# A change to a kernel

A Trainium2 kernel in raw Bass. Each change is traced through the code before it is run; then its result is given, and at the end why.

## The inputs

From the reference program:

~~~python
kernel_name = 'mk_macaron_d1_jaxref_r4_7f045b'
~~~

The reference program's inputs, by name, type and shape:

~~~text
L0_attn_hidden: float32 [8, 1024, 256]
L0_attn_Wk: float32 [64, 256]
L0_attn_Wv: float32 [64, 256]
L0_attn_Wq: float32 [64, 256]
L0_attn_Wo: float32 [256, 64]
L0_attn_ckw: float32 [64, 4]
L0_attn_ckb: float32 [64]
L0_attn_cvw: float32 [64, 4]
L0_attn_cvb: float32 [64]
L0_attn_cqw: float32 [64, 4]
L0_attn_cqb: float32 [64]
L0_attn_mW1: float32 [64, 64]
L0_attn_mW2: float32 [64, 64]
L0_attn_aW: float32 [64, 256]
L0_attn_ab: float32 [64]
L0_attn_eW: float32 [64, 256]
L0_attn_eb: float32 [64]
L0_attn_tW: float32 [64, 256]
L0_attn_tb: float32 [64]
L0_attn_norm_g: float32 [256]
L0_attn_gW: float32 [256, 256]
L0_attn_gb: float32 [256]
L0_ffn_gate_w: float32 [256, 8]
L0_ffn_w1: float32 [8, 256, 1024]
L0_ffn_w2: float32 [8, 1024, 256]
~~~

## The kernel

This version passes the check below. Parts that the changes do not touch are left out, as marked.

~~~python
from contextlib import ExitStack
import concourse.bass as bass
from concourse import mybir
F32 = mybir.dt.float32
F32R = mybir.dt.float32r
BF16 = mybir.dt.bfloat16
I32 = mybir.dt.int32
ALU = mybir.AluOpType
ACT = mybir.ActivationFunctionType
AX = mybir.AxisListType
P = 128
B, S, H = 8, 1024, 256
D = 64
CH = 128
NCH = S // CH
# ... lines 16 to 28 left out
TAPS = 4
BW = B * CH
# ... lines 31 to 50 left out
class Router:
# ... lines 52 to 84 left out
    def slots(self, dve, q, lg, last=False):
# ... lines 86 to 89 left out
        if last:
            def chunk(a):
                names = "p (b c) -> p b c" if len(a.shape) == 2 else "p (b c) e -> p b c e"
                return a.rearrange(names, c=NCH)[:, :, NCH - 1:]
# ... lines 94 to 168 left out
    def count_chunks(self, pe, chunks):
        cum, tot = (a.rearrange("p (e b c) -> p e b c", e=E, c=NCH)[:, :, :, chunks] for a in self.counts[0])
        hot = self.onehot.rearrange("p (b c) e -> p e b c", c=NCH)[:, :, :, chunks]
        if chunks.stop == NCH:
            pe.wait_ge(self.onehot_ready, 1)
        self.nc.tensor.matmul(cum, self.t["upper"][:], hot, start=True, stop=True)
        last = self.nc.tensor.matmul(tot, self.t["ones_bf"][:], hot, start=True, stop=True)
        if chunks.stop == NCH:
# ... lines 177 to 197 left out
def route(nc, sems, ctx, ps, t, name, weights, rows_stored):
    router = Router(nc, sems, ctx, ps, t, name, NT, 1)
    with nc.Block() as block:
        @block.sync
        def _(sp):
            for u in Weights.UNITS:
                weights.load(sp, 0, u)
            sp.wait_ge(rows_stored, 16 * NCH)
# ... lines 206 to 216 left out
        def _(pe):
            router.count_chunks(pe, slice(0, NCH - 1))
            router.count_chunks(pe, slice(NCH - 1, NCH))
            router.tabulate(pe, 0)
UP_PIECES, DOWN_PIECES = ([(u, f) for u in ((unit, 0), (unit, 1)) for f in range(KF)] for unit in ("up", "down"))
class Weights:
# ... lines 223 to 236 left out
    def load(self, sp, g, u):
        dram = self.t["w1" if u[0] == "up" else "w2"]
        sp.dma_start(self.raw[u][:], dram[bass.ds(g * 2 + u[1], 1), :, :].rearrange("o (k p) n -> p (o k) n", p=P)
# ... lines 240 to 262 left out
def experts(nc, sems, ctx, ps, t, name, weights, result_dram, x_copy=None, copied=None, later=None, spent=None,
            gathers_made=False):
    def sem(n):
        return sems[n]
# ... lines 267 to 269 left out
    rows, gathered, before = weights.rows, weights.gathered, weights.passes_before * PAIRS
# ... lines 271 to 318 left out
    with nc.Block() as block:
        @block.sync
        def _(sp):
            for s in spent.values() if spent else ():
                sp.sem_clear(s)
            for i in range(PT):
                sp.wait_ge(gathered[i], 16 * (before + 1))
            def units(g, some):
                for u in some:
                    sp.wait_ge(weights.low_done[u], g * KF)
                    if u in DOWN:
                        sp.wait_ge(y_done, PT * (g - 1) + 1)
                    weights.load(sp, g, u)
            units(1, UP)
            if x_copy is not None:
                sp.dma_start(*x_copy).then_inc(copied, 16)
            units(1, DOWN)
            with sp.Fori(2, PAIRS) as g:
                units(g, Weights.UNITS)
            if later:
                for u in UP:
                    sp.wait_ge(weights.low_done[u], PAIRS * KF)
                for dst, src in later.loads:
                    sp.dma_start(dst, src).then_inc(later.loaded, 16)
                sp.wait_ge(scattered, 16 * ST)
                later.load_first(sp)
# ... lines 345 to 712 left out
def first_route(nc, sems, moe, ctx, ps, t, xT_dram, weights, x_copy, x_copied):
    def sem(n):
        return sems[n]
# ... lines 716 to 731 left out
    with nc.Block() as block:
        @block.sync
        def _(sp):
            sp.dma_start(t["gate_w"][:], t["d_gate_w"].rearrange("(k p) e -> p k e", p=P)).then_inc(gate_loaded, 16)
            sp.dma_start(stage[:, 3, :], t["d_mean_w"]).then_inc(gate_loaded, 16)
            for i in range(GROUPS):
                if i >= FLIGHT:
                    sp.wait_ge(made, i - FLIGHT + 1)
                sp.dma_start(xt[i % FLIGHT][:], xT_dram[:, i * GROUP * P:(i + 1) * GROUP * P].rearrange("(k p) n -> p k n", p=P)
                             ).then_inc(loaded[i % FLIGHT], 16)
            for u in Weights.UNITS:
                weights.load(sp, 0, u)
            sp.dma_start(x_copy[0][0], x_copy[1][0]).then_inc(x_copied, 16)
# ... lines 745 to 817 left out
class AttentionInputs:
    def __init__(self, nc, ctx, sems, t, d):
# ... lines 820 to 823 left out
        self.conv_kv, self.conv_vk, self.conv_q = (sb(n, [P, TAPS + 1]) for n in ("conv_kv", "conv_vk", "conv_q"))
# ... lines 825 to 830 left out
        self.lent = [a[:, i * B * CH:(i + 1) * B * CH].rearrange("p (b n) -> p b n", b=B) for a in (stage, gate)
# ... lines 832 to 840 left out
        self.loads = [
            (self.w, d["w_x"].rearrange("(k p) n -> p k n", p=P)), (self.w_o[0:D, :], d["w_o"]), (self.w_o[D:P, :], d["w_o"]),
            (self.conv_kv[:], d["conv_kv"]), (self.conv_vk[:], d["conv_vk"]), (self.conv_q[:], d["conv_q"]),
# ... lines 844 to 846 left out
        for n, own, other in (slice(0, B // 2), slice(0, D), slice(D, P)), (slice(B // 2, B), slice(D, P), slice(0, D)):
            self.loads += [
                (self.state[own, n, 0:D], d["w2T"][:, n, :]), (self.state[own, n, D:2 * D], d["w1T"][:, n, :]),
                (self.state[own, n, 2 * D:3 * D], d["w2T"][:, n, :]), (self.read_w[own, n, 0:D], d["w2T"][:, n, :]),
                (self.read_w[other, n, 0:D], d["minus_i"][:, n, :])]
# ... lines 852 to 864 left out
    def load_first(self, sp):
        x = self.x1.rearrange("(b c t) h -> c t b h", b=B, t=CH)[0:1, :, :, :].rearrange("o t b h -> t (o b) h")
        for n, done in ((slice(0, B // 2), self.x_loaded), (slice(B // 2, B), self.x_loaded_late)):
            sp.dma_start(self.x_norm[:, n, :], x[:, n, :]).then_inc(done, 16)
def memory_attention(nc, sems, moe, ctx, ps, t, x_dram, out_dram, given):
    def sem(n):
        return sems[n]
# ... lines 872 to 875 left out
    HALF = B // 2
    HW = HALF * CH
# ... lines 878 to 883 left out
    UPPER, LOWER = slice(0, D), slice(D, P)
    SIDES = (slice(0, HALF), UPPER, LOWER), (slice(HALF, B), LOWER, UPPER)
    IN_TURN = [(h * HALF + b, SIDES[h][1]) for b in range(HALF) for h in range(2)]
    conv_kv, conv_q, b_ae, b_gt = (given.conv_kv, given.conv_vk), given.conv_q, given.b_ae, given.b_gt
# ... lines 888 to 891 left out
    raw_kv, raw_q = sb("raw_kv", [P, B, TAPS - 1 + CH]), sb("raw_q", [P, B, TAPS - 1 + CH])
    keep, eta = sb("keep", [P, B, CH]), sb("eta", [P, B, CH])
    mom = sb("mom", [P, B, CH])
    sig_ae = mom[:].rearrange("p b n -> p (b n)")
    carry = sb("carry", [P, B, CH])
    theta_log = sb("theta_log", [P, B, D])
    theta_sum = sb("theta_sum", [P, B])
    lead, idents = sb("lead", [P, B, CH]), sb("idents", [P, B, CH])
    Q, QAB = given.lent[0:2]
    KV = given.lent[2:4]
    P1, M, AB = sb("P1", [P, B, CH]), sb("M", [P, B, CH]), sb("AB", [P, B, CH])
# ... lines 903 to 912 left out
    nsum = sb("nsum", [P, 3, B])
    n1, n2, n3, n4, n5, factor = (sb(f"n{i}", [P, B]) for i in range(6))
    hid2, hid2_ab = (sb(n, [P, B, CH]) for n in ("hid2", "hid2_ab"))
    P2 = hid2
    retrieved = sb("retrieved", [P, HALF, CH])
    o_sq = squares[:].rearrange("p a b n -> p (a b n)")[:, 0:HALF * H].rearrange("p (b n) -> p b n", n=H)
    o_sum, o_mean, o_rs = sb("o_sum", [P, B]), sb("o_mean", [P, B]), sb("o_rs", [P, B])
    x2T = given.x2T
    along = sb("along", [P, 2, P])
    unread = sb("unread", [P, 1])
    consts, folded, rounded = sem("consts"), sem("folded"), sem("rounded")
    x_loaded, x_loaded_late = sem("x_loaded"), sem("x_loaded_late")
    stats_done, moments_done, rstd_done, x_normed = sem("stats_done"), sem("moments_done"), sem("rstd_done"), sem("x_normed")
    var_done, n_clipped, powered = sem("var_done"), sem("n_clipped"), sem("powered")
    x_turned, x_turned_copied, x_turned_split = sem("x_turned"), sem("x_turned_copied"), sem("x_turned_split")
    kv_made, kv_copied, q_made, q_copied = sem("kv_made"), sem("kv_copied"), sem("q_made"), sem("q_copied")
    shift_ready = sem("shift_ready")
    kv_conv, q_conv, halo_kv, halo_q = sem("kv_conv"), sem("q_conv"), sem("halo_kv"), sem("halo_q")
    ae_made, ae_sig, rates_made, keep_ready, eta_ready = (sem(n) for n in ("ae_made", "ae_sig", "rates_made", "keep_ready", "eta_ready"))
    mom_ready, carry_ready, m_ready, ab_ready, ends_ready = (sem(n) for n in ("mom_ready", "carry_ready", "m_ready", "ab_ready", "ends_ready"))
    qab_ready, mix_ready = sem("qab_ready"), sem("mix_ready")
    gate_made, gate_read = sem("gate_made"), sem("gate_read")
    t_abs, t_exp, t_ln, t_soft, t_sum, theta_ready = (sem(n) for n in ("t_abs", "t_exp", "t_ln", "t_soft", "t_sum", "theta_ready"))
    k_turned, k_squared, km_ready, knorm_ready = (sem(n) for n in ("k_turned", "k_squared", "km_ready", "knorm_ready"))
    qk_made, p1_ready = sem("qk_made"), sem("p1_ready")
    pre_made, bend_ready, hid_ready, tmp_ready, slope_ready = (sem(n) for n in ("pre_made", "bend_ready", "hid_ready", "tmp_ready", "slope_ready"))
    hid_turned, hid_turned_copied, hid_m_ready = sem("hid_turned"), sem("hid_turned_copied"), sem("hid_m_ready")
# ... lines 940 to 946 stand in the diff
    o_made, o_squared, o_meaned, o_rs_ready, gated_ready = (sem(n) for n in ("o_made", "o_squared", "o_meaned", "o_rs_ready", "gated_ready"))
    res_loaded, x2_ready, x2_stored, x2_turned, x2_turned_copied = (
        sem(n) for n in ("res_loaded", "x2_ready", "x2_stored", "x2_turned", "x2_turned_copied"))
    lg_made, lg_along, lg_turned, lg_read = sem("lg_made"), sem("lg_along"), sem("lg_turned"), sem("lg_read")
# ... lines 951 to 956 stand in the diff
    out_v = out_dram.rearrange("(b c t) h -> c t b h", b=B, t=CH)
    def step_of(a, c):
        return a[bass.ds(c, 1), :, :, :].rearrange("o t b h -> t (o b) h")
    loads = given.loads
    A, BB, C, DD = (ps[:, 2 * i:2 * i + 2, :] for i in range(4))
    def wide(pair):
        return pair.rearrange("p a (b n) -> p (a b) n", n=CH)
    FIRST_GATES = BB, A, DD, BB
    paired = DD[:, 0, :].rearrange("p (s n) -> p s n", n=CH)
    def pair_of(s):
        return [(slice(q * D, (q + 1) * D), s // 2 * HALF + 2 * q + s % 2) for q in range(2)]
    with nc.Block() as block:
        @block.sync
        def _(sp):
            def load_res(c):
# ... lines 972 to 994 stand in the diff
        @block.gpsimd
        def _(pool):
            g = nc.gpsimd
            def query_decay(c, very_first):
                pool.wait_ge(ab_ready, c + 1)
                pool.wait_ge(q_conv, TAPS * c + TAPS)
                if not very_first:
                    pool.wait_ge(pre2_made, c)
                g.tensor_tensor(QAB[:], Q[:], AB[:], ALU.mult).then_inc(qab_ready, 1)
            def mix(c, very_first):
                pool.wait_ge(ab_ready, c + 1)
                if not very_first:
                    pool.wait_ge(state_made, c)
                for n, own, other in SIDES:
                    g.tensor_tensor(MIX[:, n, own], bc(fold[:].unsqueeze(1), [P, HALF, D]),
                                    bc(AB[:, n, CH - 1:CH], [P, HALF, D]), ALU.mult)
                    g.tensor_tensor(MIX[:, n, other], bc((fold_low if own is UPPER else fold_high)[:].unsqueeze(1), [P, HALF, D]),
                                    bc(carry[:, n, CH - 1:CH], [P, HALF, D]), ALU.mult).then_inc(mix_ready, 1)
            def hidden(c, par, first):
                pool.wait_ge(ends_ready, c + 1)
                pool.wait_ge(hid_ready, c + 1)
                if not first:
                    pool.wait_ge(state_made, c)
                g.tensor_tensor(hid_m[:], bc(hid[:].unsqueeze(2), [P, B, 2, D]),
                                bc(ENDS[par][:].unsqueeze(3), [P, B, 2, D]), ALU.mult).then_inc(hid_m_ready, 1)
            def setup():
                for n, own, other in SIDES:
                    g.memset(carry[own, n, :], 0.0)
                    g.memset(state[0][other, n, :], 0.0).then_inc(folded, 1)
# ... lines 1024 to 1050 left out
            def step(c, par, first, last, norm_too=True):
# ... lines 1052 to 1066 left out
                if c + 2 < NCH:
# ... lines 1068 to 1075 left out
            for i in range(NCH // 2 - 2):
                step(i * 2 + 1, 1, False, False)
                step(i * 2 + 2, 0, False, False)
            step(NCH - 3, 1, False, False)
            step(NCH - 2, 0, False, False, norm_too=False)
            step(NCH - 1, 1, False, True, norm_too=False)
        @block.vector
        def _(dve):
            v = nc.vector
            def start():
# ... lines 1086 to 1090 left out
                v.memset(raw_kv[:, :, 0:TAPS - 1], 0.0).then_inc(halo_kv, 1)
                v.memset(raw_q[:, :, 0:TAPS - 1], 0.0).then_inc(halo_q, 1)
# ... lines 1093 to 1112 left out
                dve.wait_ge(x_loaded, 16 * c + 16)
                dve.wait_ge(x_normed, B * c - HALF)
                moments_of(c, range(B))
            def first_stats():
                dve.wait_ge(x_loaded, 16)
                moments_of(0, range(0, HALF))
                dve.wait_ge(x_loaded_late, 16)
                moments_of(0, range(HALF, B))
                dve.wait_ge(rstd_done, 2)
                for b in range(HALF, B):
                    v.tensor_scalar(x_norm[:, b, :], x_norm[:, b, :], moments[:, b, 0:1], rstd[:, b:b + 1], ALU.subtract,
                                    ALU.mult).then_inc(x_normed_late, 1)
            def split_turned(c):
                for h, src in enumerate((A, BB)):
                    dve.wait_ge(x_turned_copied, 2 * c + h + 1)
                    n = slice(h * HW, (h + 1) * HW)
                    v.tensor_tensor(xT_low[:, :, n], src, xT_high[:, :, n].bitcast(F32),
                                    ALU.subtract).then_inc(x_turned_split, 1)
            def tap(c, lane, n):
                y, x, w, done = lane
                j = TAPS - 1 - n
                dve.wait_ge(done, TAPS * c + n)
                if lane[0] is Q:
                    v.scalar_tensor_tensor(y[:], x[:, :, j:j + CH], w[:, j:j + 1], y[:], ALU.mult,
                                           ALU.add).then_inc(done, 1)
                    return
                for (m, _, _), w_m in zip(SIDES, w):
# ... lines 1140 to 1164 stand in the diff
                return a.rearrange("p b n -> p (b n)")
            def momentum_scans(c):
                dve.wait_ge(eta_ready, c + 1)
                dve.wait_ge(folded, 7)
                v.tensor_tensor_scan(run(mom[:]), run(eta[:]), run(idents[:]), 0.0, ALU.mult,
                                     ALU.add).then_inc(mom_ready, 1)
            def carry_scans(c, first):
                if not first:
                    dve.wait_ge(mix_ready, 2 * c)
                for n, _, other in SIDES:
                    last = v.tensor_tensor_scan(run(carry[other, n, :]), run(eta[other, n, :]), run(lead[other, n, :]),
                                                0.0, ALU.mult, ALU.add)
                last.then_inc(carry_ready, 1)
            def memory_scans(c, very_first):
                dve.wait_ge(keep_ready, c + 1)
                dve.wait_ge(mom_ready, c + 1)
                if not very_first:
                    dve.wait_ge(p2_ready, c)
                    dve.wait_ge(p1_ready, c)
                    dve.wait_ge(hid2_ab_ready, c)
                    dve.wait_ge(mix_ready, 2 * c)
                v.tensor_tensor_scan(run(M[:]), run(keep[:]), run(mom[:]), 0.0, ALU.mult, ALU.add).then_inc(m_ready, 1)
            def decay_scans(c, first):
                dve.wait_ge(carry_ready, c + 1)
                if not first:
                    dve.wait_ge(qab_ready, c)
                v.tensor_tensor_scan(run(AB[:]), run(keep[:]), run(carry[:]), 0.0, ALU.mult,
                                     ALU.add).then_inc(ab_ready, 1)
            def ends(c, par, first):
                dve.wait_ge(m_ready, c + 1)
                if not first:
                    dve.wait_ge(hid_m_ready, c - 1)
                for i, (n, _, _) in enumerate(SIDES):
                    v.tensor_copy(ENDS[par][:, n, i:i + 1], M[:, n, CH - 1:CH])
                    last = v.tensor_copy(ENDS[par][:, n, 1 - i:2 - i], mom[:, n, CH - 1:CH])
                last.then_inc(ends_ready, 1)
# ... lines 1201 to 1217 left out
            def keys(c, par, first):
# ... lines 1219 to 1222 left out
                for n, own, _ in SIDES:
                    last = v.tensor_tensor(KM[:, n, :, :], bc(wide(BB)[:, n, own].unsqueeze(2), [P, HALF, 2, D]),
# ... lines 1225 to 1229 left out
            def scores(c):
                dve.wait_ge(qk_made, c + 1)
                v.tensor_tensor(P1[:], wide(A), M[:], ALU.mult).then_inc(p1_ready, 1)
# ... lines 1233 to 1235 left out
                v.scalar_tensor_tensor(slope[:], hid[:], 1.0, bend[:], ALU.subtract, ALU.mult).then_inc(tmp_ready, 1)
                dve.wait_ge(tmp_ready, c + 1)
                v.scalar_tensor_tensor(slope[:], hid[:], 1.0, slope[:], ALU.add, ALU.subtract).then_inc(slope_ready, 1)
            def residual(c):
                dve.wait_ge(res_made, c + 1)
                dve.wait_ge(slope_ready, c + 1)
                v.scalar_tensor_tensor(dpre[:], wide(C)[:, :, D:P], 0.5, slope[:], ALU.mult, ALU.mult).then_inc(dpre_ready, 1)
            def norm_sums(c):
                dve.wait_ge(squared, 3 * c + 3)
                v.tensor_reduce(nsum[:], squares[:], AX.X, ALU.add).then_inc(nsum_ready, 1)
            def norm_products(c, par):
                dve.wait_ge(nsum_ready, c + 1)
                dve.wait_ge(knorm_ready, c + 1)
                v.tensor_tensor(n1[:], nsum[:, 0, :], nsum[:, 1, :], ALU.mult).then_inc(small, 1)
                v.tensor_tensor(n2[:], nsum[:, 2, :], KNORM[par][:], ALU.mult).then_inc(small, 1)
                dve.wait_ge(small, 4 * c + 2)
                v.tensor_tensor(n3[:], n1[:], n2[:], ALU.add).then_inc(small, 1)
                dve.wait_ge(small, 4 * c + 3)
                v.tensor_scalar(n4[:], n3[:], 0.04, EPS * EPS, ALU.mult, ALU.max).then_inc(n_clipped, 1)
            def gradients(c, par):
                dve.wait_ge(powered, c + 1)
                dve.wait_ge(theta_ready, c + 1)
                v.scalar_tensor_tensor(factor[:], n5[:], 1.0, THETA[par][:], ALU.min, ALU.mult).then_inc(small, 1)
                dve.wait_ge(small, 4 * c + 4)
                v.tensor_tensor(grad_w1[:], dpre[:], bc(factor[:].unsqueeze(2), [P, B, D]),
                                ALU.mult).then_inc(grad_w1_ready, 1)
                v.tensor_tensor(grad_w2[:], wide(C)[:, :, 0:D], bc(factor[:].unsqueeze(2), [P, B, D]),
# ... lines 1263 to 1269 stand in the diff
                dve.wait_ge(hid2_ab_ready, c + 1)
                v.tensor_tensor(P2[:], wide(DD), M[:], ALU.mult).then_inc(p2_ready, 1)
            def output_mean(c, h):
                n = slice(h * HALF, (h + 1) * HALF)
                dve.wait_ge(o_squared, B * c + HALF * (h + 1))
                v.tensor_scalar(o_mean[:, n], o_sum[:, n], 1.0 / H, EPS, ALU.mult, ALU.add).then_inc(o_meaned, 1)
            def gated_output(c, par, h, src=DD, mean_of_second=False):
                dve.wait_ge(o_rs_ready, 2 * c + h + 1)
                src = src.rearrange("p a (b n) -> p (a b) n", n=H)
                for b in range(HALF):
                    if b == 1 and mean_of_second:
                        output_mean(c, 1)
                    bb = h * HALF + b
                    last = v.scalar_tensor_tensor(GATES[par][:, bb, 0:H], src[:, b, :], o_rs[:, bb:bb + 1],
                                                  GATES[par][:, bb, 0:H], ALU.mult, ALU.mult)
                last.then_inc(gated_ready, 1)
            def logits(c):
                dve.wait_ge(lg_turned, c + 1)
                v.tensor_copy(t["logits"][:].rearrange("p (b c) e -> p b c e", c=NCH)[:, :, bass.ds(c, 1), :],
                              C[:, 1, 2 * P:4 * P].rearrange("p (b o w) -> p b o w", o=1, w=GATE_COLS)[:, :, :, 0:E]
                              ).then_inc(lg_read, 1)
            def earlier_marks(c):
                dve.wait_ge(lg_read, c + 1)
                lg = t["logits"][:].rearrange("p (b c) e -> p b c e", c=NCH)[:, :, 0:c, :]
                marks(nc, dve, t, lg, lg, *(t[n][:].rearrange("p (b c) -> p b c", c=NCH)[:, :, 0:c] for n in ("top", "rank")),
                      t["onehot"][:].rearrange("p (b c) e -> p b c e", c=NCH)[:, :, 0:c, :], mark_chain, 0, marked)
            def last_decayed_hidden(c, h):
                n = slice(h * HALF, (h + 1) * HALF)
                dve.wait_ge(hid2_ready, c + h + 1)
                v.tensor_tensor(hid2_ab[:, n, :], hid2[:, n, :], AB[:, n, :], ALU.mult).then_inc(hid2_ab_ready, 1)
            def last_second_scores(c, h):
# ... lines 1301 to 1303 left out
                v.tensor_tensor(P2[:, n, :], wide(DD)[:, n, :], M[:, n, :], ALU.mult).then_inc(p2_ready, 1)
# ... lines 1305 to 1327 left out
                                ALU.add).then_inc(x2_late, 1)
                logits(c - 1)
                earlier_marks(c)
            def step(c, par, first, norm_too=True):
                split_turned(c + 1)
                if first:
                    norm_sums(c)
                    norm_products(c, par)
                    softplus(c, par)
                    thetas(c, par)
                    gradients(c, par)
                else:
                    slope_of(c)
                    softplus(c, par)
                    output_mean(c - 1, 1)
                    residual(c)
                    gated_output(c - 1, 1 - par, 1)
                    norm_sums(c)
                    thetas(c, par)
                    norm_products(c, par)
                    if norm_too:
                        batch_stats(c + 2, range(0, EARLY_STATS))
                    gradients(c, par)
                    if norm_too:
                        batch_stats(c + 2, range(EARLY_STATS, B))
                        aggregate(c + 2, range(B))
                if first:
                    carry_scans(c, True)
# ... lines 1356 to 1365 stand in the diff
                momentum_scans(c + 1)
                if not first:
                    second_scores(c, par)
# ... lines 1369 to 1377 stand in the diff
                if not first:
                    logits(c - 1)
                scores(c + 1)
                key_norms(c + 1, 1 - par)
                gated_output(c, par, 0)
            start()
# ... lines 1384 to 1390 stand in the diff
            gates(0, 0, (2, 3), True, True)
            memory_scans(0, True)
            ends(0, 0, True)
            keys(0, 0, True)
            scores(0)
            slope_of(0)
            residual(0)
            key_norms(0, 0, first_k_sq)
            step(0, 0, True)
            for i in range(NCH // 2 - 2):
                step(i * 2 + 1, 1, False)
                step(i * 2 + 2, 0, False)
            step(NCH - 3, 1, False)
            step(NCH - 2, 0, False, norm_too=False)
            last_step(NCH - 1, 1)
            logits(NCH - 1)
        @block.scalar
        def _(act):
            s = nc.scalar
            def turned(c, first, load=True):
                if not first:
                    act.wait_ge(gate_made, 4 * c)
                for h, src in enumerate((A, BB)):
                    act.wait_ge(x_turned, 2 * c + h + 1)
                    if h and load:
                        act.dma_start(x_norm[:], step_of(x_v, c + 1)).then_inc(x_loaded, 16)
                    s.copy(xT_high[:, :, h * HW:(h + 1) * HW], src).then_inc(x_turned_copied, 1)
            def logits(c):
                act.wait_ge(lg_made, c + 1)
                s.copy(along[:].rearrange("p h c -> p (h c)"), C[:, 1, 0:2 * CH]).then_inc(lg_along, 1)
# ... lines 1421 to 1430 left out
            def kv_projection(c):
                act.wait_ge(halo_kv, c + 1)
                act.wait_ge(kv_made, c + 1)
                s.copy(raw_kv[:, :, TAPS - 1:], wide(A)).then_inc(kv_copied, 1)
            def last_tap(c, par, first):
# ... lines 1436 to 1438 left out
                for (n, _, _), w in zip(SIDES, conv_kv):
                    last = s.activation(KV[par][:, n, :], raw_kv[:, n, TAPS - 1:], ACT.Identity, bias=w[:, TAPS:TAPS + 1],
                                        scale=w[:, TAPS - 1:TAPS])
                last.then_inc(kv_conv, 1)
            def q_projection(c, very_first):
                act.wait_ge(halo_q, c + 1)
                act.wait_ge(q_made, c + 1)
                s.copy(raw_q[:, :, TAPS - 1:], wide(C if very_first else BB)).then_inc(q_copied, 1)
            def query_tap(c, very_first):
# ... lines 1448 to 1451 left out
                s.activation(Q[:], raw_q[:, :, TAPS - 1:], ACT.Identity, bias=conv_q[:, TAPS:TAPS + 1],
                             scale=conv_q[:, TAPS - 1:TAPS]).then_inc(q_conv, 1)
# ... lines 1454 to 1460 left out
            def keep_rates(c, first):
                src = DD if first else BB
# ... lines 1463 to 1465 left out
                for n, own, _ in SIDES:
                    s.activation(carry[own, n, 0:1], wide(src)[own, n, 0:1], ACT.Copy, bias=0.95, scale=-0.05)
                s.activation(keep[:, :, 1:], wide(src)[:, :, 1:], ACT.Copy, bias=0.95, scale=-0.05).then_inc(keep_ready, 1)
            def momentum_rates(c):
                act.wait_ge(rates_made, 2 * c + 2)
                for n, _, other in SIDES:
                    s.activation(lead[other, n, 0:1], wide(A)[other, n, 0:1], ACT.Copy, bias=0.5, scale=0.45)
                s.activation(eta[:, :, 1:], wide(A)[:, :, 1:], ACT.Copy, bias=0.5, scale=0.45).then_inc(eta_ready, 1)
# ... lines 1474 to 1488 left out
            def keys(c, first, final=False):
# ... lines 1490 to 1493 left out
                if not first:
                    act.wait_ge(grad_w1_ready, c)
                for n, own, _ in SIDES:
                    last = s.activation((first_k_sq if first else k_sq)[:, n, :], wide(BB)[:, n, own], ACT.Square)
                last.then_inc(k_squared, 1)
            def hidden(c, first):
                act.wait_ge(pre_made, c + 1)
                if not first:
                    act.wait_ge(slope_ready, c)
                    act.wait_ge(hid_m_ready, c)
                s.activation(hid[:], wide(C)[:, :, 0:D], ACT.Silu).then_inc(hid_ready, 1)
                s.activation(bend[:], wide(C)[:, :, 0:D], ACT.Tanh, scale=0.5).then_inc(bend_ready, 1)
            def hidden_turned(c, par, first):
                act.wait_ge(hid_turned, c + 1)
                for n, own, _ in SIDES:
                    last = s.copy(KV[par][own, n, :], wide(C)[own, 1:HALF + 1, :] if own is UPPER else wide(C)[own, n, :])
                last.then_inc(hid_turned_copied, 1)
                if not first:
                    output_norms(c - 1, first, 1)
                    act.wait_ge(o_squared, B * c)
                s.activation(squares[:, 0, :, :], hid[:], ACT.Square).then_inc(squared, 1)
            def gradients(c):
                act.wait_ge(dpre_ready, c + 1)
                s.activation(squares[:, 1, :, :], wide(C)[:, :, 0:D], ACT.Square).then_inc(squared, 1)
                s.activation(squares[:, 2, :, :], dpre[:], ACT.Square).then_inc(squared, 1)
            def second_hidden(c):
                act.wait_ge(pre2_made, c + 1)
# ... lines 1521 to 1526 stand in the diff
            def new_state(c, par):
                act.wait_ge(state_made, c + 1)
                new = wide(C)
                s.copy(state[1 - par][:, HALF:B, 0:D], new[:, HALF:B, D:P])
                s.copy(state[1 - par][:, :, D:3 * D], new).then_inc(state_copied, 1)
                for n, own, _ in SIDES:
                    last = s.copy(read_w[own, n, 0:D], new[own, n, D:P])
                last.then_inc(state_copied, 1)
            def new_turned(n):
                act.wait_ge(state_turned, n + 1)
                for n, own, other in SIDES:
                    last = s.mul(read_w[other, n, D:P], wide(C)[other, n, own], -1.0)
                last.then_inc(w2_copied, 1)
            def new_gram(n):
                act.wait_ge(gram_made, n + 1)
                for n, own, _ in SIDES:
                    last = s.copy(read_w[own, n, D:P], C[:, 0, :].rearrange("p (b n) -> p b n", n=D)[own, n, :])
                last.then_inc(gram_copied, 1)
            def output_norms(c, first, h, src=DD):
                act.wait_ge(o_made, 2 * c + h + 1)
                if h or not first:
                    act.wait_ge(o_squared, B * c + HALF * h)
                if h == 0 and not first:
                    act.wait_ge(o_meaned, 2 * c)
                o = src.rearrange("p a (b n) -> p (a b) n", n=H)
                for b in range(HALF):
                    bb = h * HALF + b
                    s.activation(o_sq[:, b, :], o[:, b, :], ACT.Square,
                                 accum_out=o_sum[:, bb:bb + 1]).then_inc(o_squared, 1)
            def result_turned(c, h, src=DD):
                act.wait_ge(x2_turned, 2 * c + h + 1)
                s.copy(x2T[:, :, h * HW:(h + 1) * HW], src).then_inc(x2_turned_copied, 1)
            def last_second_hidden(c, h):
                n = slice(h * HALF, (h + 1) * HALF)
                act.wait_ge(pre2_made, c + h + 1)
                s.activation(hid2[:, n, :], wide(DD)[:, n, :], ACT.Silu).then_inc(hid2_ready, 1)
            def last_retrieve(c, h):
                act.wait_ge(ret_made, c + h + 1)
                s.copy(retrieved[:, 2 * h:2 * h + 2, :], BB[:, h, 0:2 * CH].rearrange("p (s n) -> p s n", n=CH)
# ... lines 1566 to 1620 left out
            s.activation(unread[:], t["minus_half"][:, 0:1], ACT.Silu)
            s.copy(idents[:], bc(t["ident"][:].unsqueeze(1), [P, B, CH])).then_inc(folded, 1)
# ... lines 1623 to 1638 left out
            for i in range(NCH // 2 - 2):
                step(i * 2 + 1, 1, False)
                step(i * 2 + 2, 0, False)
            step(NCH - 3, 1, False)
            step(NCH - 2, 0, False, load=False, final=True)
            last_step(NCH - 1, 1)
            result_turned(NCH - 1, 0, BB)
            result_turned(NCH - 1, 1, DD)
            logits(NCH - 1)
        @block.tensor
        def _(pe):
            mm = nc.tensor.matmul
            def turn_x(c, first):
                for h, dst in enumerate((A, BB)):
# ... lines 1653 to 1657 left out
                    for b in range(HALF):
                        for k in range(KH):
                            last = nc.tensor.transpose(dst[:, k, b * CH:(b + 1) * CH],
# ... lines 1661 to 1689 left out
            def first_rates():
                pe.wait_ge(ae_sig, 1)
                pe.wait_ge(kv_copied, 1)
                rate_rows(DD, slice(0, D))
# ... lines 1694 to 1701 left out
            def gate_pair(c, i, dst):
                for j in range(2):
                    b = 2 * i + j
                    n = slice(b * CH, (b + 1) * CH)
# ... lines 1706 to 1717 left out
            def turn_keys(par, dst):
                for b in range(B):
                    last = nc.tensor.transpose(wide(dst)[:, b, :], KV[par][:, b, :], t["ident"][:])
                last.then_inc(k_turned, 1)
            def score(par, dst):
                for b, rows in IN_TURN:
                    last = mm(wide(dst)[:, b, :], KV[par][rows, b, :], Q[rows, b, :], start=True, stop=True)
                last.then_inc(qk_made, 1)
            def keys(c, par, first=False):
                pe.wait_ge(kv_conv, TAPS * c + TAPS)
                pe.wait_ge(gate_read, 4 * c + (4 if first else 3))
                turn_keys(par, BB)
            def queries(c, par):
                pe.wait_ge(q_conv, TAPS * c + TAPS)
                pe.wait_ge(gate_read, 4 * c + 4)
                score(par, A)
            def hidden(c, par, first):
                pe.wait_ge(kv_conv, TAPS * c + TAPS)
# ... lines 1736 to 1739 left out
                for b, rows in IN_TURN:
                    last = mm(wide(C)[:, b, 0:D], KV[par][rows, b, :], state[par][rows, b, D:2 * D], start=True, stop=True)
                last.then_inc(pre_made, 1)
            def hidden_turned(c):
# ... lines 1744 to 1746 left out
                for b in range(1, B):
                    last = nc.tensor.transpose(wide(C)[:, b, :], hid[:, b - 1:b + 1, :].rearrange("p b n -> p (b n)"),
                                               t["ident"][:])
                last.then_inc(hid_turned, 1)
            def residual(c, par):
                pe.wait_ge(hid_turned_copied, c + 1)
                pe.wait_ge(gram_copied, c + 1)
                for b in range(B):
                    last = mm(wide(C)[:, b, :], KV[par][:, b, :], read_w[:, b, :], start=True, stop=True)
                last.then_inc(res_made, 1)
            def second_hidden(c, par, first):
# ... lines 1758 to 1762 left out
                for i in range(HALF):
                    for n, own, _ in SIDES:
                        b = n.start + i
                        mm(wide(DD)[own, i, :], state[par][:, b, D:2 * D], QAB[:, b, :], start=True, stop=False)
                    for n, own, _ in SIDES:
                        b = n.start + i
                        last = mm(wide(DD)[own, i, :], grad_w1[:, b, :], P1[:, b, :], start=False, stop=True)
                last.then_inc(pre2_made, 1)
            def last_second_hidden(c, par, h):
                if h == 0:
                    pe.wait_ge(grad_w1_ready, c + 1)
                    pe.wait_ge(p1_ready, c + 1)
                    pe.wait_ge(qab_ready, c + 1)
                    pe.wait_ge(x2_turned_copied, 2 * c)
                for b in range(h * HALF, (h + 1) * HALF):
                    for rows in (slice(0, D), slice(D, P)):
                        mm(wide(DD)[rows, b, :], state[par][:, b, D:2 * D], QAB[:, b, :], start=True, stop=False)
                    for rows in (slice(0, D), slice(D, P)):
                        last = mm(wide(DD)[rows, b, :], grad_w1[:, b, :], P1[:, b, :], start=False, stop=True)
                last.then_inc(pre2_made, 1)
            def last_second_scores(c, par, h):
                pe.wait_ge(hid2_ready, c + h + 1)
                n, rows, _ = SIDES[h]
                for b in range(n.start, n.stop):
                    last = mm(wide(DD)[:, b, :], KV[par][rows, b, :], hid2[rows, b, :], start=True, stop=True)
                last.then_inc(hh_made, 1)
            def last_retrieve(c, par, h):
                pe.wait_ge(hid2_ab_ready, c + h + 1)
                pe.wait_ge(p2_ready, c + h + 1)
                pe.wait_ge(grad_w2_ready, c + 1)
                pe.wait_ge(k_squared, c + 1)
                for s in range(2 * h, 2 * h + 2):
                    at = BB[:, h, (s % 2) * CH:(s % 2 + 1) * CH]
                    for rows, b in pair_of(s):
                        mm(at[rows, :], state[par][:, b, 2 * D:3 * D], hid2_ab[:, b, :], start=True, stop=False)
                    for rows, b in pair_of(s):
                        last = mm(at[rows, :], grad_w2[:, b, :], P2[:, b, :], start=False, stop=True)
# ... lines 1800 to 1805 stand in the diff
            def retrieve(c, par):
                pe.wait_ge(hid2_ab_ready, c + 1)
                pe.wait_ge(p2_ready, c + 1)
                for s in range(HALF):
                    for rows, b in pair_of(s):
                        mm(paired[rows, s, :], state[par][:, b, 2 * D:3 * D], hid2_ab[:, b, :], start=True, stop=False)
                    for rows, b in pair_of(s):
                        last = mm(paired[rows, s, :], grad_w2[:, b, :], P2[:, b, :], start=False, stop=True)
                last.then_inc(ret_made, 1)
            def new_state(c, par):
                pe.wait_ge(mix_ready, 2 * c + 2)
                pe.wait_ge(km_ready, c + 1)
                pe.wait_ge(hid_m_ready, c + 1)
                pe.wait_ge(grad_w2_ready, c + 1)
                for b in range(B):
                    dst = wide(C)[:, b, :]
                    mm(dst, MIX[:, b, :], state[par][:, b, D:3 * D], start=True, stop=False, skip_group_check=True)
                    mm(dst[:, 0:D], KM[:, b, :, :].rearrange("p a n -> p (a n)"), grad_w1[:, b, :],
                       start=False, stop=False, skip_group_check=True)
                    last = mm(dst[:, D:P], hid_m[:, b, :, :].rearrange("p a n -> p (a n)"), grad_w2[:, b, :],
                              start=False, stop=True, skip_group_check=True)
                last.then_inc(state_made, 1)
            def turn_state(st):
                for b in range(B):
                    cols = slice(D, 3 * D) if b < HALF else slice(0, 2 * D)
                    last = nc.tensor.transpose(wide(C)[:, b, :], st[:, b, cols], t["ident"][:])
                last.then_inc(state_turned, 1)
            def gram(n):
                pe.wait_ge(consts, 16 * len(loads))
                pe.wait_ge(w2_copied, n + 1)
                for n, own, other in SIDES:
                    for b in range(n.start, n.stop):
                        w2 = read_w[other, b, D:P]
                        last = mm(C[own, 0, b * D:(b + 1) * D], w2, w2, start=True, stop=True)
                last.then_inc(gram_made, 1)
            def outputs(c, h, dst=DD):
                if h == 0:
                    pe.wait_ge(ret_copied, c + 1)
                elif dst is DD:
# ... lines 1845 to 1852 left out
            def turn_result(c, h):
# ... lines 1854 to 1858 left out
                turn_half(h, DD)
            def last_turn_result(c):
# ... lines 1861 to 1865 left out
                turn_half(1, DD)
                pe.wait_ge(lg_read, NCH)
                logit_products(c, (0,))
            def turn_half(h, dst):
                for b in range(HALF):
                    for k in range(KH):
                        last = nc.tensor.transpose(dst[:, k, b * CH:(b + 1) * CH],
                                                   x_res[:, h * HALF + b, k * P:(k + 1) * P], t["ident"][:])
                last.then_inc(x2_turned, 1)
            def logit_products(c, halves=(0, 1)):
                for h in halves:
                    pe.wait_ge(x2_turned_copied, 2 * c + h + 1)
                    for k in range(KH):
                        for j in range(HALF):
                            cols = slice(j * GATE_COLS, (j + 1) * GATE_COLS)
                            n = slice((h * HALF + j) * CH, (h * HALF + j + 1) * CH)
                            last = mm(C[cols, 1, h * CH:(h + 1) * CH], t["gate_c"][:, k, :], x2T[:, k, n],
# ... lines 1883 to 1956 left out
            unread_products(5, 1, DD)
# ... lines 1958 to 1981 left out
            for i in range(NCH // 2 - 1):
                step(i * 2 + 1, 1, False)
                step(i * 2 + 2, 0, False)
            last_step(NCH - 1, 1)
            last_turn_result(NCH - 1)
            logit_products(NCH - 1, (1,))
            logit_turn(NCH - 1)
def build(nc, d):
    with ExitStack() as sems, ExitStack() as first_sems, ExitStack() as whole:
        def keep(n, shape, dt=F32):
            return whole.enter_context(nc.sbuf_tensor(n, shape, dt))
        ps = whole.enter_context(nc.psum_tensor("ps", [P, 8, 512], F32))
# ... lines 1994 to 2009 left out
        first = Semaphores(nc, first_sems, "first_")
# ... lines 2011 to 2031 left out
def kernel(**inputs):
# ... lines 2033 to 2041 left out
    arrays = {
# ... lines 2043 to 2046 left out
        "conv_kv": np.concatenate([np.concatenate([a["ckw"], a["ckb"][:, None]], 1),
# ... lines 2048 to 2050 left out
        "conv_q": np.concatenate([np.concatenate([a["cqw"], a["cqb"][:, None]], 1)] * 2, 0),
# ... lines 2052 to 2071 left out
~~~

## The check

Each version is built for the chip and then run in the instruction-level simulator with its race detector on. The run must end, and the outputs must be finite and agree with the reference within bounds. A version can fail by a data race, a semaphore race, a deadlock, NaN or inf, wrong values, a read of memory that it has not written, or a refusal by the build. The simulator fills memory that was never written with NaN and refuses most reads of bytes that still belong to an earlier tile. The race detector takes semaphore waits and drains, with what follows from them, as order. Queue order serves between TensorE's matmuls and transposes, except in the row-tile case below; on another engine it does not order a compute instruction's write after an earlier compute instruction's read, whatever the distance. It also counts as data races, when nothing orders them, two engines on one PSUM bank and 32-partition quadrant, reads included; two matmuls from different row tiles of one tiling mode into one bank and quadrant; and two Pool instructions in which different Q7 cores both read or both write the same 16 partitions, the cores being counted from each operand's start partition. A wait on an engine's compute instruction covers its earlier compute instructions. Most reads of SBUF or PSUM bytes last written under another tensor's name are refused, padding included.

## Change 1, to the kernel above

~~~diff
--- before.py
+++ after.py
@@ -940,7 +940,6 @@
     res_made, dpre_ready, squared, nsum_ready, small = (sem(n) for n in ("res_made", "dpre_ready", "squared", "nsum_ready", "small"))
     grad_w1_ready, grad_w2_ready = sem("grad_w1_ready"), sem("grad_w2_ready")
     pre2_made, hid2_ready, hid2_ab_ready = (sem(n) for n in ("pre2_made", "hid2_ready", "hid2_ab_ready"))
-    hid2_doubled = sem("hid2_doubled")
     hh_made, p2_ready, ret_made, ret_copied = (sem(n) for n in ("hh_made", "p2_ready", "ret_made", "ret_copied"))
     state_made, state_copied, state_turned, w2_copied, gram_made, gram_copied = (
         sem(n) for n in ("state_made", "state_copied", "state_turned", "w2_copied", "gram_made", "gram_copied"))
@@ -951,6 +950,7 @@
     x2_late = sem("x2_late")
     mark_chain, marked = sem("mark_chain"), sem("marked")
     b_halved = sem("b_halved")
+    hid2_doubled = sem("hid2_doubled")
     half_b_ae = sb("half_b_ae", [P, 1])
     x_normed_late = sem("x_normed_late")
     x_v = x_dram.rearrange("(b c t) h -> c t b h", b=B, t=CH)
@@ -972,23 +972,16 @@
                 sp.dma_start(x_res[:], step_of(x_v, c)).then_inc(res_loaded, 16)
             def store(c):
                 sp.dma_start(step_of(out_v, c), x_res[:]).then_inc(x2_stored, 16)
-            def double_hidden(c):
-                sp.wait_ge(hid2_ready, c + 1)
-                for n, own, other in SIDES:
-                    sp.dma_start(hid2[other, n, :], hid2[own, n, :]).then_inc(hid2_doubled, 16)
             load_res(0)
             for n, s in moe.items():
                 if not n.startswith("pool_dma"):
                     sp.sem_clear(s)
-            double_hidden(0)
             for c in range(NCH - 1):
                 sp.wait_ge(x2_ready, 2 * c + 2)
                 store(c)
                 sp.wait_ge(x2_stored, 16 * c + 16)
                 sp.wait_ge(x2_turned, 2 * c + 2)
                 load_res(c + 1)
-                if c + 2 < NCH:
-                    double_hidden(c + 1)
             sp.wait_ge(x2_ready, 2 * NCH - 1)
             sp.wait_ge(x2_late, 1)
             store(NCH - 1)
@@ -1140,25 +1133,16 @@
                     last = v.scalar_tensor_tensor(y[:, m, :], x[:, m, j:j + CH], w_m[:, j:j + 1], y[:, m, :], ALU.mult,
                                                   ALU.add)
                 last.then_inc(done, 1)
-            def convolve_keys(c, par):
-                for n in range(1, TAPS):
+            def key_taps(c, par, taps):
+                for n in taps:
                     tap(c, (KV[par], raw_kv, conv_kv, kv_conv), n)
+                if taps.stop < TAPS:
+                    return
                 dve.wait_ge(kv_conv, TAPS * c + TAPS)
                 v.tensor_copy(raw_kv[:, :, 0:TAPS - 1], raw_kv[:, :, CH:CH + TAPS - 1]).then_inc(halo_kv, 1)
             def convolve_queries(c):
-                for n in range(1, TAPS - 1):
+                for n in range(1, TAPS):
                     tap(c, (Q, raw_q, conv_q, q_conv), n)
-                convolve_rest(c)
-            def convolve_first(c, par):
-                for lane in (Q, raw_q, conv_q, q_conv), (KV[par], raw_kv, conv_kv, kv_conv):
-                    for n in range(1, TAPS - 1):
-                        tap(c, lane, n)
-            def convolve(c, par):
-                tap(c, (KV[par], raw_kv, conv_kv, kv_conv), TAPS - 1)
-                dve.wait_ge(kv_conv, TAPS * c + TAPS)
-                v.tensor_copy(raw_kv[:, :, 0:TAPS - 1], raw_kv[:, :, CH:CH + TAPS - 1]).then_inc(halo_kv, 1)
-            def convolve_rest(c):
-                tap(c, (Q, raw_q, conv_q, q_conv), TAPS - 1)
                 dve.wait_ge(q_conv, TAPS * c + TAPS)
                 v.tensor_copy(raw_q[:, :, 0:TAPS - 1], raw_q[:, :, CH:CH + TAPS - 1]).then_inc(halo_q, 1)
             def run(a):
@@ -1263,7 +1247,7 @@
                                 ALU.mult).then_inc(grad_w2_ready, 1)
             def decayed_hidden(c):
                 dve.wait_ge(hid2_ready, c + 1)
-                dve.wait_ge(hid2_doubled, 32 * (c + 1))
+                dve.wait_ge(hid2_doubled, c + 1)
                 v.tensor_tensor(hid2_ab[:], hid2[:], AB[:], ALU.mult).then_inc(hid2_ab_ready, 1)
             def second_scores(c, par):
                 dve.wait_ge(hh_made, c + 1)
@@ -1356,10 +1340,10 @@
                     decay_scans(c, True)
                 if first:
                     stats_of(c + 2)
-                convolve_first(c + 1, 1 - par)
+                convolve_queries(c + 1)
+                key_taps(c + 1, 1 - par, range(1, 2))
                 decayed_hidden(c)
-                convolve(c + 1, 1 - par)
-                convolve_rest(c + 1)
+                key_taps(c + 1, 1 - par, range(2, TAPS))
                 if first:
                     second_scores(c, par)
                 gates(c + 1, 1 - par, (0,), first)
@@ -1369,9 +1353,9 @@
                 carry_scans(c + 1, False)
                 gates(c + 1, 1 - par, (1,), first)
                 memory_scans(c + 1, False)
+                ends(c + 1, 1 - par, first)
                 decay_scans(c + 1, False)
                 gates(c + 1, 1 - par, (2, 3), first)
-                ends(c + 1, 1 - par, first)
                 if norm_too:
                     keys(c + 1, 1 - par, False)
                 output_mean(c, 0)
@@ -1384,7 +1368,7 @@
             first_stats()
             split_turned(0)
             stats_of(1)
-            convolve_keys(0, 0)
+            key_taps(0, 0, range(1, TAPS))
             convolve_queries(0)
             gates(0, 0, (0, 1), True, True)
             momentum_scans(0)
@@ -1521,6 +1505,9 @@
                 for n, own, _ in SIDES:
                     last = s.activation(hid2[own, n, :], wide(DD)[own, 0:HALF, :], ACT.Silu)
                 last.then_inc(hid2_ready, 1)
+                for n, own, other in SIDES:
+                    last = s.activation(hid2[other, n, :], wide(DD)[own, 0:HALF, :], ACT.Silu)
+                last.then_inc(hid2_doubled, 1)
             def retrieve(c):
                 act.wait_ge(ret_made, c + 1)
                 s.copy(retrieved[:], paired).then_inc(ret_copied, 1)
@@ -1800,6 +1787,7 @@
                 last.then_inc(ret_made, 1)
             def second_scores(c, par):
                 pe.wait_ge(hid2_ready, c + 1)
+                pe.wait_ge(hid2_doubled, c + 1)
                 for b, rows in IN_TURN:
                     last = mm(wide(DD)[:, b, :], KV[par][rows, b, :], hid2[rows, b, :], start=True, stop=True)
                 last.then_inc(hh_made, 1)
~~~

### Trace

1. The hunks in order.
 - Hunk 1 drops `hid2_doubled = sem("hid2_doubled")` after `hid2_ab_ready`.
 - Hunk 2 declares it again after `b_halved`.
 - Hunk 3 removes `double_hidden` from SP: two DMAs per chunk copying `hid2[own]` to `hid2[other]`, and the wait on `hid2_ready`.
 - Hunk 4 rewrites the tap helpers on VectorE (`KV`, `Q`, `raw_kv`, `raw_q`; `kv_conv`, `q_conv`, `halo_kv`, `halo_q`).
 - Hunk 5 changes the VectorE wait from `32 * (c + 1)` to `c + 1`.
 - Hunk 6 reorders taps around `decayed_hidden`.
 - Hunk 7 moves `ends` ahead of `decay_scans` and the last gates (`ENDS`, `M`, `mom`).
 - Hunk 8 renames the startup call.
 - Hunk 9 adds two Silu activations on ScalarE, from bank 6 of `DD` to `hid2[other]`.
 - Hunk 10 adds a TensorE wait in `second_scores`.

2. Semaphore count. Before, SP doubled chunk 0, then `c + 1` for c = 0..5, so chunks 0..6, 32 per chunk. Now ScalarE's `second_hidden` runs for chunks 0..6 (chunk 7 uses `last_second_hidden`), adding 1 each. VectorE waits 1, 4, 7 at chunks 0, 3, 6, and `second_scores` on TensorE waits the same. Every visible wait has been rescaled. `hid2_doubled` is still assigned before the block's closures use it, and only one engine increments it. The last chunk's helpers wait on `hid2_ready` at 8 and 9, a count the change leaves alone.

3. SP removal. Do other SP actions lean on the removed `sp.wait_ge(hid2_ready, c + 1)`? `store(c)` has `x2_ready` at `2 * c + 2`; `load_res(c + 1)` has `x2_stored` and `x2_turned`. Both conditions for `x_res` are stated, and `hid2` is no longer touched by SP. This closes.

4. New activations: legality and values. `SIDES[0]` gives n = 0:4, own = 0:64, other = 64:128; `SIDES[1]` gives n = 4:8, own = 64:128, other = 0:64. Input `wide(DD)[own, 0:HALF, :]` is [64, 4, 128], output `hid2[other, n, :]` is [64, 4, 128]. TensorE wrote `wide(DD)[own, i, :]` for i = 0..3, batch `n.start + i`, so these are the written columns, and the same Silu makes the doubled half equal to the own half. ScalarE may read PSUM and write SBUF. Output partitions are shifted by 64 from the input; both start on a quadrant boundary, and each operand takes its partitions from its own dim 0. The Trainium skill page on SBUF gives dim 0 of each operand as the source of its partitions and states no tie between the two operands. The first-read question for `hid2[other]` closes: `decayed_hidden` waits for the doubling before its full read.

5. Could the extra read of `DD` race with TensorE? The first pair signals `hid2_ready` before the second pair reads bank 6. `second_scores` on TensorE writes all of `wide(DD)`, hence banks 6 and 7. Without a further wait that would collide, but the added line `pe.wait_ge(hid2_doubled, c + 1)` precedes it, and the increment sits on the second activation of the pair, covering the first. The other visible waiter on `hid2_ready`, `decayed_hidden`, does not touch `DD`. TensorE's step order is left out; nothing printed writes `DD` between `second_hidden` and `second_scores`.

6. Could the write of `hid2[other]` overtake readers of the previous chunk? `P2 = hid2`. VectorE writes `P2[:]` in chunk c - 1, TensorE's `retrieve` reads it after `p2_ready`. The new writes follow `act.wait_ge(pre2_made, c + 1)`; `second_hidden` of chunk c reuses `DD`, which held the earlier `paired` result, so it stands behind `retrieve(c - 1)` on TensorE. Matmuls complete in program order, as the Trainium skill page on TensorE states. That chain also covers `hid2_ab`'s read of `hid2`, since `retrieve` waits on `hid2_ab_ready`. Later, `P2[:]` overwrites both halves: VectorE has waited `hid2_doubled` in `decayed_hidden` and `hh_made` in `second_scores`. Both directions are ordered.

7. Taps. `key_taps(c + 1, 1 - par, range(1, 2))`: stop 2 < 4, so it returns after tap 1. `range(2, TAPS)` does taps 2 and 3, then waits `TAPS * c + TAPS` and copies the halo. For chunk 1: the last tap from ScalarE brings `kv_conv` to 5; tap 1 waits 5 and makes 6; tap 2 waits 6; tap 3 waits 7 and makes 8; the copy waits 8. Queries run 5..8 the same way without interruption. At startup `range(1, 4)` runs all three. Chunk 7 ends at 32 on both counters. Each halo copy moves columns 128:131 to 0:3, with every tap read already waited. `halo_q` and `halo_kv` still rise by 1 per chunk.

8. Does finishing queries first introduce a cycle? Before, query taps 1 and 2 also preceded `decayed_hidden(c)`; ScalarE's contribution is the same first increment. Tap 3 needs only VectorE's own increment. So the reach into ScalarE is unchanged, and key tap 1 asks for no more than before.

9. Does a lost implied order matter? Formerly full `q_conv` stood after full `kv_conv` on VectorE; now it comes earlier. TensorE's `queries` prints only `q_conv` and `gate_read` waits, yet `score` reads `KV[par]`. With `q_conv` at 8 for chunk 1, key taps may be unfinished. The second wait is `gate_read >= 4 * c + 4`. The body of the gates helper is left out, but VectorE calls the gates of chunk c + 1 after the last key tap. TensorE's `keys` also waits on full `kv_conv` and, without `first`, on `gate_read` only at `4 * c + 3`, which suits being issued before `queries`; one observed wait on TensorE would cover `score`. The step order is left out, so this rests on call order and stays a modest risk. Pool's `query_decay` waits for `ab_ready` as well, which comes later on VectorE, so it loses nothing.

10. `ends` earlier. For `ends(c + 1)` it waits `m_ready` at c + 2, made by the preceding `memory_scans`, which has also waited `mom_ready`. The wait on `hid_m_ready >= c` concerns the older use of the same `ENDS` parity. Could it block VectorE before `decay_scans`? `carry_scans(c + 1)` has already waited `mix_ready` at 2c + 2; Pool's `mix(c)` waits `state_made >= c`, and TensorE's `new_state(c - 1)` waits `hid_m_ready >= c`. It is therefore already met; for c = 0 it is skipped, and for c = 3 the value 3 is behind `state_made` 3. No cycle.

11. `ends_ready` no longer covers `decay_scans` and the last gates. Its printed waiter is Pool's `hidden`, which reads `hid` and `ENDS` and writes `hid_m`, with its own waits on `hid_ready` and `state_made`; neither `AB` nor gates enter. `mix` and `query_decay` wait `ab_ready` themselves. Nothing printed loses its order.

12. Weighing. The riskiest new access is the second ScalarE read of `DD` bank 6 after `hid2_ready`, closed by `pe.wait_ge(hid2_doubled, c + 1)`. The residual doubt is `score` reading `KV` after an earlier `q_conv`, covered if `keys` precedes it on TensorE or `gate_read` comes from VectorE. No printed line leads to a failure, so the forecast is a pass.

Verdict before the run: it passes the check (chance of passing: 81 in 100).

### Result

The version passed the check. It also gave the right result on a Trainium2 chip.

## Why change 1 passed

A near version failed with a data race:

~~~text
PsumBankConflict: PSUM bank conflict (core 0): PE WRITE(ps) and the earlier Activation READ(ps) both use PSUM bank 6, partitions 0-31, and nothing orders them: the earlier instruction is Activation instruction #363 and engine PE is only synchronized with Activation instructions through #362.
Prior Instruction I-4264 : ACT Activation out=[dt.float32@att_hid2_set+65536:[[1024, 64], [1, 512]]] in=[dt.float32@ps_set+3072:[[4096, 64], [1, 512]], 0, 1, 0] func=ActivationFunctionType.Silu 
[cut]
~~~

From that version to this one:

~~~diff
--- before.py
+++ after.py
@@ -1788,4 +1788,5 @@
             def second_scores(c, par):
                 pe.wait_ge(hid2_ready, c + 1)
+                pe.wait_ge(hid2_doubled, c + 1)
                 for b, rows in IN_TURN:
                     last = mm(wide(DD)[:, b, :], KV[par][rows, b, :], hid2[rows, b, :], start=True, stop=True)
~~~

The tightest place is bank 6 of `DD`. `second_hidden` on ScalarE now reads `wide(DD)[own, 0:HALF, :]` twice: the first pair of Silu activations ends with `hid2_ready`, the second pair, which writes `hid2[other, n, :]`, ends with `hid2_doubled`. TensorE's `second_scores` then writes all eight blocks of `wide(DD)`, banks 6 and 7. `hid2_ready` promises only the first pair, so `pe.wait_ge(hid2_doubled, c + 1)` is what holds TensorE back. The increment sits on the second activation of that pair, and by the check's rule a wait on an engine's compute instruction covers its earlier compute instructions.

The near version lacks only that line. Its message names Activation #363, with PE ordered only through #362. The input offset 3072 is 6 × 512, bank 6, on 64 partitions; the output offset 65536 is 64 rows of 1024, partition 64. That is the first doubling activation, `other` = `LOWER`. The message, cut as shown, does not print the PE instruction; it is likely the first matmul of `second_scores`.

The deciding rule, two engines on one bank and quadrant unordered, is in the message and the check. The Trainium skill's PSUM page reports the same collision as a hardware error; no chip run of the near version is shown.

The trace in hindsight. Steps 4 and 5 decided it: they placed the new read in bank 6 and closed it with the added TensorE wait, which the near version's message confirms. Step 5 has a false phrase, "The other visible waiter on `hid2_ready`, `decayed_hidden`". `last_decayed_hidden` and TensorE's `last_second_scores` wait on it too, at 8 and 9, and the latter writes `DD`; it belongs to chunk 7, which has no doubling, and the last doubling, of chunk 6, lies behind `hid2_doubled` at 7. The recounted numbers of steps 2, 7 and 10 hold. Steps 6 and 9 rested on TensorE's step order, and step 9 also on the gates helper, both left out. The pass settles step 9's doubt about `score` reading `KV` for the check.

To carry over. When a second ScalarE read of a PSUM bank is added after the increment that used to mark the bank as read, check that the next TensorE writer of that bank and quadrant is ordered behind the new read: by a wait, its own or through another engine that has waited, for an increment on the new read or on a later compute instruction of ScalarE, or by an explicit drain of ScalarE that TensorE has waited for.
